# A change to a kernel

A Trainium2 kernel in Tile for eight cores. Each change is traced through the code before it is run; then its result is given, and at the end why.

## The inputs

From the reference program:

~~~python
kernel_name = 'mk_macaron_d1_jaxref_r8_fd63cd'
_drawn_inputs = setup_float32
def setup_float32(seed: int=0):
    np.random.seed(seed)
    _w = jnp.asarray
    def _L0_attn_setup():
        import jax, jax.numpy as jnp
        import numpy as np
        B, N, D = (2, 256, 128)
        H, FD, HD = (16, 16, 64)
        ENC = 64
        EPS = 1e-12
        RD = 4.0
        RRD = 2.0
        R2 = float(np.sqrt(2.0))
        def taylor_exp(x):
            x2 = (x[..., :, None] * x[..., None, :]).reshape(*x.shape[:-1], FD * FD) / R2
            return jnp.concatenate([jnp.ones_like(x[..., :1]), x / RRD, x2 / RD], axis=-1)
        key = jax.random.key(0)
        ks = jax.random.split(key, 7)
        s = 1.0 / np.sqrt(D)
        x = jax.random.normal(ks[0], (B, N, D), dtype=jnp.float32)
        Wq = jax.random.normal(ks[1], (H * FD, D), dtype=jnp.float32) * s
        Wk = jax.random.normal(ks[2], (H * FD, D), dtype=jnp.float32) * s
        Wv = jax.random.normal(ks[3], (H * HD, D), dtype=jnp.float32) * s
        Wk_enc = jax.random.normal(ks[4], (H * FD, D), dtype=jnp.float32) * s
        Wv_enc = jax.random.normal(ks[5], (H * HD, D), dtype=jnp.float32) * s
        Wout = jax.random.normal(ks[6], (D, H * HD), dtype=jnp.float32) * s
        return {'x': x, 'Wq': Wq, 'Wk': Wk, 'Wv': Wv, 'Wk_enc': Wk_enc, 'Wv_enc': Wv_enc, 'Wout': Wout}
    _L0_attn_in = _L0_attn_setup()
    def _L0_ffn_setup():
        import jax, jax.numpy as jnp
        import numpy as np
        from math import ceil
        CAPACITY_FACTOR = 2.0
        MIN_CAPACITY = 4
        key = jax.random.key(0)
        ks = jax.random.split(key, 4)
        B, S, D, Di, E = (4, 256, 128, 512, 8)
        x = jax.random.normal(ks[0], (B, S, D), dtype=jnp.float32)
        Wr = jax.random.normal(ks[1], (D, E), dtype=jnp.float32) * D ** (-0.5)
        W1 = jax.random.normal(ks[2], (E, D, Di), dtype=jnp.float32) * D ** (-0.5)
        b1 = jnp.zeros((E, Di), dtype=jnp.float32)
        W2 = jax.random.normal(ks[3], (E, Di, D), dtype=jnp.float32) * Di ** (-0.5)
        b2 = jnp.zeros((E, D), dtype=jnp.float32)
        return {'x': x, 'Wr': Wr, 'W1': W1, 'b1': b1, 'W2': W2, 'b2': b2}
    _L0_ffn_in = _L0_ffn_setup()
    _d = {'L0_attn_x': _L0_attn_in['x'], 'L0_attn_Wq': _L0_attn_in['Wq'], 'L0_attn_Wk': _L0_attn_in['Wk'], 'L0_attn_Wv': _L0_attn_in['Wv'], 'L0_attn_Wk_enc': _L0_attn_in['Wk_enc'], 'L0_attn_Wv_enc': _L0_attn_in['Wv_enc'], 'L0_attn_Wout': _L0_attn_in['Wout'], 'L0_ffn_Wr': _L0_ffn_in['Wr'], 'L0_ffn_W1': _L0_ffn_in['W1'], 'L0_ffn_b1': _L0_ffn_in['b1'], 'L0_ffn_W2': _L0_ffn_in['W2'], 'L0_ffn_b2': _L0_ffn_in['b2']}
    _x0 = _d['L0_attn_x']
    _d['L0_attn_x'] = jax.random.normal(jax.random.fold_in(jax.random.key(0), 1), (16, 256, 128), dtype=_x0.dtype)
    del _x0
    return _d
def setup_float32(seed=0):
    import zlib
    import numpy as np
    out = dict(_drawn_inputs(seed))
    spreads = {'L0_ffn_b1': (0.0, 0.1), 'L0_ffn_b2': (0.0, 0.1)}
    factors = {}
    for name, (base, spread) in spreads.items():
        noise = np.random.default_rng([zlib.crc32(name.encode()), seed]).standard_normal(out[name].shape)
        drawn = base * np.exp(spread * noise) if base else spread * noise
        out[name] = jnp.asarray(drawn.astype(out[name].dtype))
    for name, factor in factors.items():
        out[name] = (out[name] * factor).astype(out[name].dtype)
    return out
def setup_inputs():
    return {k: jnp.asarray(v).astype(jnp.bfloat16) for k, v in setup_float32(0).items()}
~~~

## The kernel

This version passes the check below.

~~~python
from contextlib import nullcontext
import numpy as np
import ml_dtypes
import concourse.bass as bass
from concourse import mybir
from concourse.libnrt import ArmIdentity, PhysicalAddress, get_dma_mask_from_physical
F32 = mybir.dt.float32
BF16 = mybir.dt.bfloat16
F16 = mybir.dt.float16
ACTF = mybir.ActivationFunctionType
ALU = mybir.AluOpType
AX = mybir.AxisListType
GROUPS = [list(range(8))]
NT = 16
ROUNDS = 5
HP = 400
CAP = 1024
def input_shard_spec():
    return {"L0_attn_x": (("core_a", "core_b", "hbm"), None, None)}
def _consts():
    bf = ml_dtypes.bfloat16
    p = np.arange(128)
    t = p % NT
    dif = np.eye(128)
    dif[127, :] -= 1.0
    cb = np.concatenate([np.eye(128), dif], 1).astype(np.float32).astype(bf)
    offs = [(t + 1) / 17.0 ** (r + 1) for r in range(ROUNDS)] + [0.0 * t]
    selt = (t[:, None] == np.arange(NT + 1)[None, :])
    upd = np.zeros((128, ROUNDS, NT + 1))
    for r in range(ROUNDS):
        upd[:, r, :NT] = -(17.0 ** -(r + 1))
        upd[:, r, NT] = NT * 17.0 ** -(r + 1) + offs[r + 1] - (offs[r] if r else 0.0)
    msk = np.stack([(p // 16) % 2 == 0, (p // 16) % 2 == 1], 1)
    cf = np.concatenate([np.eye(128), offs[0][:, None], msk, selt, upd.reshape(128, -1)], 1).astype(np.float32)
    return cb, cf
class Pump:
    def __init__(self):
        self.q = []
    def add(self, gen):
        self.q.append([gen, 0])
    def slot(self):
        for it in list(self.q):
            if it[1] > 0:
                it[1] -= 1
                continue
            try:
                n = next(it[0])
                it[1] = (n or 1) - 1
            except StopIteration:
                self.q.remove(it)
    def drain(self):
        while self.q:
            for it in self.q:
                it[1] = 0
            self.slot()
def kernel(tc, ins, outs):
    nc = tc.nc
    x_in = ins["L0_attn_x"]
    out = outs[0]
    V, S, G, T = nc.vector, nc.scalar, nc.gpsimd, nc.tensor
    with tc.sbuf_pool(name="cst", bufs=1) as cp, tc.sbuf_pool(name="wk", bufs=2) as wp, \
            tc.psum_pool(name="ps", bufs=2) as pp:
        def px_t(dt=F32, name="px"):
            return pp.tile([128, 512], dt, name=name, tag="px", bufs=2)
        def one(dt=F32, name="one"):
            return pp.tile([128, 512 if dt == F32 else 1024], dt, name=name, tag="one", bufs=2)
        def big(name="big"):
            return pp.tile([128, 512], F32, name=name, tag="big", bufs=3)
        def aux(dt=F32, name="aux"):
            return pp.tile([128, 512 if dt == F32 else 1024], dt, name=name, tag="aux", bufs=1)
        cb_, cf_ = _consts()
        xb = cp.tile([128, 4, 128], BF16, name="xb")
        nc.sync.dma_start(out=xb[:], in_=x_in[:, :, :].rearrange("b (c p) d -> p (b c) d", p=128))
        cb = cp.tile([128, 256], BF16, name="cb")
        S.dma_start(out=cb[:], in_=nc.inline_tensor(cb_, name="c_b")[:, :])
        wr = cp.tile([128, 8], BF16, name="wr")
        S.dma_start(out=wr[:], in_=ins["L0_ffn_Wr"][:, :])
        S.preload_act_table_set("gelu_and_others")
        cf = cp.tile(list(cf_.shape), F32, name="cf")
        nc.sync.dma_start(out=cf[:], in_=nc.inline_tensor(cf_, name="c_f")[:, :])
        w1 = cp.tile([128, 8, 512], BF16, name="w1")
        w1p = cp.tile([128, 8, 512], BF16, name="w1p")
        w2 = cp.tile([128, 8, 4, 128], BF16, name="w2")
        w1r = cp.tile([128, 6, 512], BF16, name="w1r")
        w1rs = ins["L0_ffn_W1"][:, 127:128, :].rearrange("e d h -> d e h").to_broadcast([128, 8, 512])
        w1s = ins["L0_ffn_W1"][:, :, :].rearrange("e d h -> d e h")
        w2s = ins["L0_ffn_W2"][:, :, :].rearrange("e (p c) d -> p e c d", c=4)
        nc.sync.dma_start(out=w1[:, 0:2], in_=w1s[:, 0:2])
        nc.sync.dma_start(out=w1p[127:128, :, :], in_=ins["L0_ffn_b1"][:, :])
        nc.sync.dma_start(out=w1[:, 2:4], in_=w1s[:, 2:4])
        nc.sync.dma_start(out=w2[:, 0:2], in_=w2s[:, 0:2])
        nc.sync.dma_start(out=w1r[:, 0:2], in_=w1rs[:, 2:4])
        nc.sync.dma_start(out=w1[:, 4:8], in_=w1s[:, 4:8])
        nc.sync.dma_start(out=w2[:, 2:4], in_=w2s[:, 2:4])
        nc.sync.dma_start(out=w1r[:, 2:6], in_=w1rs[:, 4:8])
        nc.sync.dma_start(out=w2[:, 4:8], in_=w2s[:, 4:8])
        identb, dif = cb[:, 0:128], cb[:, 128:256]
        identf = cf[:, 0:128]
        thr0 = cf[:, 128:129]
        mska = cf[:, 129:131]
        NU = ROUNDS * (NT + 1)
        warm = cp.tile([128, 512], BF16, name="warm")
        V.memset(warm[:], 1.0)
        nhalf = cp.tile([128, 4], F32, name="nhalf")
        V.memset(nhalf[:], -0.5)
        nones = cp.tile([128, 128], F32, name="nones")
        V.memset(nones[:], -1.0 / 128)
        hib = {}
        for f in (1, 2):
            for b in range(2):
                h = cp.tile([128, 2, 128], BF16, name="hi%d%d" % (f, b))
                G.memset(h[:, :, 127:128], 1.0)
                hib[f, b] = h
        gbp = [cp.tile([128, 128], BF16, name="gbp%d" % f) for f in range(2)]
        for f in range(2):
            G.memset(gbp[f][:], 0.0)
        def prep_w1(e, eng):
            p = px_t(name="pw")
            T.matmul(p[:], lhsT=dif, rhs=w1[:, e, :], start=True, stop=True)
            if eng is S:
                S.copy(w1p[0:127, e, :], p[0:127, :])
            else:
                V.tensor_copy(w1p[0:127, e, :], p[0:127, :])
        def sub_w1(e, ne):
            V.tensor_tensor(w1p[0:127, e:e + ne, :], w1[0:127, e:e + ne, :], w1r[0:127, e - 2:e - 2 + ne, :], ALU.subtract)
        def eng_last(eng):
            return [i for i in nc.cur_bb.bb.instructions if i.engine == eng][-1]
        def dve_last():
            return [i for i in nc.cur_bb.bb.instructions if i.engine == mybir.EngineType.DVE][-1]
        last = {}
        def stats(x, nm, b):
            st = wp.tile([128, 2, 6], F32, name=nm + "st", tag="st", bufs=2)
            mv = wp.tile([128, 2, 2], F32, name=nm + "mv", tag="mv", bufs=4)
            for k in range(2):
                V.bn_stats(st[:, k, :], x[:, 2 * b + k, :])
            for k in range(2):
                V.bn_aggr(mv[:, k, :], st[:, k, :])
            ve = wp.tile([128, 2], F32, name=nm + "ve", tag="ve", bufs=2)
            V.tensor_scalar(ve[:], mv[:, :, 1], 1e-5, None, ALU.add)
            rs = wp.tile([128, 2], F32, name=nm + "rs", tag="rs", bufs=4)
            last["pow"] = G.tensor_tensor(rs[:], ve[:], nhalf[:, 0:2], ALU.pow).ins
            return mv, rs
        def hi_of(x, nm, b, mv, rs, eng=None):
            hi = hib[1 if nm == "f1" else 2, b]
            for k in range(2):
                (eng or V).tensor_scalar(hi[:, k, 0:127], x[:, 2 * b + k, 0:127], mv[:, k, 0:1], rs[:, k:k + 1], ALU.subtract, ALU.mult)
            return hi
        def hi_T(hi, hiT, b):
            pt = one(BF16, name="pt")
            for k in range(2):
                T.transpose(pt[:, k * 128:(k + 1) * 128], hi[:, k, :], identb)
            V.tensor_copy(hiT[:, b * 256:(b + 1) * 256], pt[:, 0:256])
        def xhat1(x, nm, b, mv, rs, hiT):
            hi_T(hi_of(x, nm, b, mv, rs), hiT, b)
        wrc = cp.tile([128, 8], F32, name="wrc")
        def scores(nm, pl, b0, nb, rss, sc, scr):
            raw = pl.rearrange("p (b e) -> p b e", e=8)
            mx = wp.tile([128, nb], F32, name=nm + "mx", tag="mx", bufs=2)
            V.tensor_reduce(mx[:], raw, AX.X, ALU.max)
            lg = wp.tile([128, nb, 8], F32, name=nm + "lg", tag="lg", bufs=2)
            V.tensor_tensor(lg[:], raw, mx[:, :, None].to_broadcast([128, nb, 8]), ALU.subtract)
            for j, rs in enumerate(rss):
                V.tensor_tensor(lg[:, 2 * j:2 * j + 2], lg[:, 2 * j:2 * j + 2], rs[:, :, None].to_broadcast([128, 2, 8]), ALU.mult)
            th = wp.tile([128, nb, 8], F32, name=nm + "th", tag="th", bufs=2)
            S.activation(th[:], lg[:], ACTF.Tanh, scale=-0.5)
            V.tensor_scalar(th[:], th[:], 1.0, None, ALU.add)
            V.reciprocal(th[:], th[:])
            V.tensor_scalar(th[:], th[:], 2.0, -1.0, ALU.mult, ALU.add)
            sm = wp.tile([128, nb], F32, name=nm + "sm", tag="sm", bufs=2)
            V.tensor_reduce(sm[:], th[:], AX.X, ALU.add)
            V.reciprocal(sm[:], sm[:])
            for j in range(nb // 2):
                V.tensor_tensor(scr[:, b0 + 2 * j:b0 + 2 * j + 2], th[:, 2 * j:2 * j + 2, :, None].to_broadcast([128, 2, 8, NT]),
                                sm[:, 2 * j:2 * j + 2, None, None].to_broadcast([128, 2, 8, NT]), ALU.mult)
            V.tensor_tensor(sc[:, b0:b0 + nb, :], th[:],
                            sm[:, :, None].to_broadcast([128, nb, 8]), ALU.mult)
        def keyrep(nm, scr, kb, b):
            kT = one(name="kT")
            for k in range(2):
                T.transpose(kT[:, k * 128:(k + 1) * 128], scr[:, 2 * b + k].rearrange("p e t -> p (e t)"), identf)
            (S.copy if nm == "f2" and b == 0 else V.tensor_copy)(kb[:, b * 256:(b + 1) * 256], kT[:, 0:256])
        def pool_last():
            return [i for i in nc.cur_bb.bb.instructions if i.engine == mybir.EngineType.Pool][-1]
        def search(nm, sc, kb, gates, wait1, wait2):
            fi = 0 if nm == "f1" else 1
            if nm == "f1":
                yield 2
                with tc.issue_after([i for i in nc.cur_bb.bb.instructions if i.engine == mybir.EngineType.PE][-1]):
                    keyrep("f1", scr, kb1, 0)
                    keyrep("f1", scr, kb1, 1)
            vals = cp.tile([128, 512], F32, name=nm + "vals")
            with tc.collective(replica_groups=GROUPS, shared_outs=[vals[:]], sems=1) as cc:
                inc = cc.remote_dma_broadcast_einops(vals[:], kb[:], remote_sem=cc.sems[0],
                                                     rearrange="R (S t) n -> S (R t) n")
                cc.wait_inc(cc.sems[0], inc, acquire=[vals[:]])
            if nm == "f1":
                late_dmas()
            yield wait1
            upd = upds[fi]
            thr = thr0
            def count(thr):
                junk = wp.tile([128, 512], BF16, name=nm + "junk", tag="junk")
                cnt = wp.tile([128, 1], F16, name=nm + "cnt", tag="cnt")
                cnt_ins[0] = V.tensor_scalar(junk[:], vals[:], thr, None, ALU.is_ge, ALU.add, accum_out=cnt[:])
                return cnt
            cnt_ins = [None]
            n0 = len(nc.cur_bb.bb.instructions)
            with tc.issue_after(last["evac"]):
                cnt = count(thr)
            last["hold"] = [i for i in nc.cur_bb.bb.instructions[n0:] if i.engine == mybir.EngineType.DVE][0]
            if True:
                for r in range(ROUNDS):
                    pc = aux(name="pc")
                    yield 2 if r or nm == "f1" else 1
                    with tc.issue_after(eng_last(mybir.EngineType.PE)):
                        T.matmul(pc[:, 0:NT + 1], lhsT=cnt[:, 0:1].to_broadcast([128, 128]), rhs=selt[:], start=True, stop=True)
                    if r:
                        V.tensor_tensor(upd[:, r, NT:NT + 1], thr, upd[:, r, NT:NT + 1], ALU.add)
                    jk = wp.tile([128, NT + 1], F32, name=nm + "jk", tag="jk")
                    thrt = wp.tile([128, 1], F32, name=nm + "thr", tag="thr", bufs=3)
                    V.scalar_tensor_tensor(jk[:], pc[:, 0:NT + 1], CAP - 0.5, upd[:, r, :], ALU.is_lt, ALU.mult, accum_out=thrt[:])
                    thr = thrt[:, 0:1]
                    if r + 1 < ROUNDS:
                        cnt = count(thr)
            lov = thrt
            trecv = wp.tile([128, 8, 1], F32, name=nm + "trecv", tag="trecv")
            with tc.collective(replica_groups=GROUPS, shared_outs=[trecv[:]], sems=1) as cc:
                inc = cc.remote_dma_broadcast_einops(trecv[:], lov[:], remote_sem=cc.sems[0],
                                                     repeat="R p f -> S p R f")
                cc.wait_inc(cc.sems[0], inc, acquire=[trecv[:]])
            yield wait2
            yield from hp(gating(nm, fi, trecv, sc, gates))
        def gating(nm, fi, trecv, sc, gates):
            g = wp.tile([128, 4, 8], F32, name=nm + "g", tag="g")
            with tc.issue_after(last["evac"]):
                V.tensor_tensor(g[:], sc[:], trecv[:].rearrange("p r f -> p f r").to_broadcast([128, 4, 8]), ALU.is_ge)
            gf = wp.tile([128, 4, 8], F32, name=nm + "gf", tag="gf")
            V.scalar_tensor_tensor(gf[:], g[:], 0.5, sc[:], ALU.mult, ALU.mult)
            gb = gbp[fi]
            last["hold"] = V.tensor_copy(gb[:, 0:32], gf[:].rearrange("p b e -> p (b e)")).ins
            yield 1
            pg = aux(BF16, name="pg")
            with tc.issue_after(eng_last(mybir.EngineType.PE)):
                T.transpose(pg[:, 0:128], gb[:], identb)
            last["pehold"] = eng_last(mybir.EngineType.PE)
            gates["gf"] = gf
            for b in range(2 if nm == "f2" else 1):
                dg = wp.tile([128, 16, 128], BF16, name=nm + "dg", tag="dg%d" % b, bufs=1)
                gv = gf[:, 2 * b:2 * b + 2, :].rearrange("p k e -> p (k e)")
                nv, na = (0, 8) if b else (8, 0)
                if nm == "f1":
                    nv = 7
                G.affine_select(dg[:, nv:16 - na, :], gv[:, nv:16 - na, None].to_broadcast([128, 16 - nv - na, 128]), [[0, 16 - nv - na], [1, 128]],
                                ALU.is_equal, 0.0, base=0, channel_multiplier=-1)
                for j in range(16 - na, 16):
                    S.activation(dg[:, j, :], identb, ACTF.Copy, scale=gv[:, j:j + 1])
                for j in range(nv):
                    V.tensor_scalar(dg[:, j, :], identb, gv[:, j:j + 1], None, ALU.mult)
                    if b == 0 and j == (6 if nm == 'f1' else 2):
                        gT = wp.tile([128, 128], BF16, name=nm + "gT", tag="gT")
                        V.tensor_copy(gT[:], pg[:, 0:128])
                        gates["gT"] = gT
                yield 2
                gates["dg%d" % b] = dg
        def hp(gen):
            while True:
                with tc.high_priority(offset=HP):
                    try:
                        n = next(gen)
                    except StopIteration:
                        return
                yield n
        def combine(nm, b, gates, xes, x, x_out):
            while "dg%d" % b not in gates or len(xes[b]) < 8:
                yield 1
            pa = (aux if b else one)(name="pa")
            T.matmul(pa[:, 0:256], lhsT=gates["gT"][:], rhs=b2bd[:, b * 256:(b + 1) * 256],
                     start=True, stop=False, skip_group_check=True)
            dg = gates["dg%d" % b]
            for e in range(8):
                for k in range(2):
                    T.matmul(pa[:, k * 128:(k + 1) * 128], lhsT=dg[:, k * 8 + e, :], rhs=xes[b][e][:, k * 128:(k + 1) * 128],
                             start=False, stop=e == 7, skip_group_check=True)
            last["pehold"] = eng_last(mybir.EngineType.PE)
            last["hold"] = V.tensor_tensor(x_out[:, 2 * b:2 * b + 2, :].rearrange("p b d -> p (b d)"), pa[:, 0:256],
                                           x[:, 2 * b:2 * b + 2, :].rearrange("p b d -> p (b d)"), ALU.add).ins
        units = [(b, e) for b in range(2) for e in range(8)]
        def ffn_main(nm, hiT, xes, pump, hook=None):
            ph = {}
            hs = {}
            def w1m(u):
                b, e = units[u]
                if hook:
                    hook(u)
                h = wp.tile([128, 4, 256], BF16, name=nm + "h", tag="h", bufs=3)
                hold = last.pop("pehold", None)
                for cc in range(2):
                    p = big()
                    for c in range(2):
                        with tc.issue_after(hold) if hold is not None else nullcontext():
                          T.matmul(p[:, c * 256:(c + 1) * 256], lhsT=w1p[:, e, 2 * cc + c::4], rhs=hiT[:, b * 256:(b + 1) * 256],
                                 start=True, stop=True)
                    S.activation(h[:, 2 * cc:2 * cc + 2].rearrange("p c t -> p (c t)"), p[:], ACTF.Gelu)
                hs[u] = h
            w1m(0)
            for u in range(16):
                b, e = units[u]
                if u + 1 < 16:
                    w1m(u + 1)
                pump.slot()
                h = hs.pop(u)
                px = px_t()
                for k in range(2):
                    for c in range(4):
                        T.matmul(px[:, k * 128:(k + 1) * 128], lhsT=h[:, c, k * 128:(k + 1) * 128], rhs=w2[:, e, c, :],
                                 start=(c == 0), stop=(c == 3))
                with tc.issue_after(last["hold"]) if last.get("hold") is not None else nullcontext():
                    if nm == "f1" and b and "x1" in gates1:
                        acc1(e, px)
                        xes[b].append(None)
                    else:
                        xe = wp.tile([128, 256], BF16, name=nm + "xe", tag="xe", bufs=16)
                        if nm == "f2" and u in (3, 5, 7):
                            S.copy(xe[:], px[:, 0:256])
                        else:
                            last["evac"] = V.tensor_copy(xe[:], px[:, 0:256]).ins
                        xes[b].append(xe)
                last["hold"] = None
                pump.slot()
        def zero(t, sl=None):
            ap = t[:].bitcast(F32)
            G.memset(ap, 0.0)
        b2bd = cp.tile([128, 512], BF16, name="b2bd")
        zero(b2bd)
        wqn = cp.tile([128, 2, 128], BF16, name="wqn")
        wkn = cp.tile([128, 2, 128], BF16, name="wkn")
        wken = cp.tile([128, 2, 128], BF16, name="wken")
        wvn = cp.tile([128, 8, 128], BF16, name="wvn")
        wven = cp.tile([128, 8, 128], BF16, name="wven")
        won = cp.tile([128, 8, 128], BF16, name="won")
        for tl, k in ((wqn, "Wq"), (wkn, "Wk"), (wken, "Wk_enc")):
            nc.sync.dma_start(out=tl[:], in_=ins["L0_attn_" + k][:, :].rearrange("(p c) d -> p c d", c=2))
        def late_dmas():
            with tc.issue_after(pool_last()):
                G.memset(wven[0:1, 0, 0:2], 0.0)
                zero(qpt[1])
                for e in every:
                    G.memset(e[:].rearrange("p r d -> p (r d)").bitcast(F32), 0.0)
            first = nc.sync.dma_start(out=wven[:], in_=ins["L0_attn_Wv_enc"][:, :].rearrange("(p c) d -> p c d", c=8)).ins
            with tc.issue_after(first):
                nc.sync.dma_start(out=wvn[:], in_=ins["L0_attn_Wv"][:, :].rearrange("(p c) d -> p c d", c=8))
                nc.sync.dma_start(out=won[:], in_=ins["L0_attn_Wout"][:, :].rearrange("d (c h) -> d c h", c=8))
                for b in range(4):
                    nc.sync.dma_start(out=b2bd[8 * b:8 * b + 8, b * 128:(b + 1) * 128], in_=ins["L0_ffn_b2"][:, :])
        every = [cp.tile([128, 8, 256], BF16, name="every%d" % b) for b in range(2)]
        vt = cp.tile([128, 4, 16, 65], BF16, name="vt")
        vbdt = cp.tile([128, 2080], BF16, name="vbd")
        vbd = vbdt[:].rearrange("p (b r s e) -> p b r s e", b=2, r=8, s=2)
        G.memset(vt[:, :, :, 64:65], 1.0)
        zero(vbdt)
        for s in range(2):
            G.memset(vbd[64 * s:64 * s + 64, :, :, s, 64:65], 1.0)
        x1 = cp.tile([128, 4, 128], F32, name="x1")
        x2 = cp.tile([128, 4, 128], F32, name="x2")
        x3 = cp.tile([128, 4, 128], BF16, name="x3")
        hiT1 = cp.tile([128, 512], BF16, name="hiT1")
        hiT2 = cp.tile([128, 512], BF16, name="hiT2")
        xT = cp.tile([128, 512], F32, name="xT")
        xTb = cp.tile([128, 512], BF16, name="xTb")
        wr3 = cp.tile([128, 3, 8], BF16, name="wr3")
        wrt = cp.tile([128, 8], F32, name="wrt")
        sc1 = cp.tile([128, 4, 8], F32, name="sc1")
        sc2 = cp.tile([128, 4, 8], F32, name="sc2")
        kb1 = cp.tile([128, 512], F32, name="kb1")
        scr = cp.tile([128, 4, 8, NT], F32, name="scr")
        kb2 = cp.tile([128, 512], F32, name="kb2")
        selt = cp.tile([128, NT + 1], F16, name="selt")
        upds = [cp.tile([128, ROUNDS, NT + 1], F32, name="upd%d" % f) for f in range(2)]
        wrf = cp.tile([128, 8], F32, name="wrf")
        def dummy(n):
            for _ in range(n):
                T.matmul(pwm[:, 0:512], lhsT=warm[:, 0:128], rhs=warm[:], start=True, stop=True)
        pwm = big(name="pwm")
        with tc.manual_schedule(engines={mybir.EngineType.PE, mybir.EngineType.DVE, mybir.EngineType.Activation}):
            dummy(6)
            st0 = stats(xb, "f1", 0)
            pt = one(BF16, name="ptx")
            for b in range(4):
                T.transpose(pt[:, b * 128:(b + 1) * 128], xb[:, b, :], identb)
            S.copy(xTb[:], pt[:, 0:512])
            V.tensor_copy(wrf[:], wr[:])
            st1 = stats(xb, "f1", 1)
            ps = one(name="pse")
            T.matmul(ps[:, 0:8], lhsT=nones[:], rhs=wrf[:], start=True, stop=True)
            prep_w1(0, S)
            V.tensor_tensor(wrc[:], ps[:, 0:8], wrf[:], ALU.add)
            V.tensor_copy(wr3[:, 0, :], wrc[:])
            V.tensor_tensor(wrt[:], wrc[:], wr3[:, 0, :], ALU.subtract)
            hi0 = hi_of(xb, "f1", 0, *st0)
            V.tensor_copy(wr3[:, 1, :], wrt[:])
            V.tensor_tensor(wr3[:, 2, :], wrt[:], wr3[:, 1, :], ALU.subtract)
            dummy(1)
            hi_T(hi0, hiT1, 0)
            pl = px_t(name="pl")
            for b in range(4):
                for j in range(3):
                    T.matmul(pl[:, b * 8:(b + 1) * 8], lhsT=xTb[:, b * 128:(b + 1) * 128], rhs=wr3[:, j, :], start=j == 0, stop=j == 2)
            prep_w1(1, S)
        with tc.issue_after(last["pow"]):
            G.tensor_copy(selt[:], cf[:, 131:132 + NT])
            for u in upds:
                G.tensor_copy(u[:].rearrange("p r j -> p (r j)"), cf[:, 132 + NT:132 + NT + NU])
        with tc.high_priority():
            scores("f1", pl[:, 0:32], 0, 4, [st0[1], st1[1]], sc1, scr)
        xhat1(xb, "f1", 1, *st1, hiT1)
        wqT = cp.tile([128, 256], BF16, name="wqT")
        wkT = cp.tile([128, 256], BF16, name="wkT")
        wkeT = cp.tile([128, 256], BF16, name="wkeT")
        wvT = cp.tile([128, 1024], BF16, name="wvT")
        wveT = cp.tile([128, 1024], BF16, name="wveT")
        woT = cp.tile([128, 8, 128], BF16, name="woT")
        def weights():
            yield 11
            for src, dst, n in ((wqn, wqT, 2), (wkn, wkT, 2), (wken, wkeT, 2), (wvn, wvT, 8), (wven, wveT, 8), (won, None, 8)):
                p = one(BF16, name="pwt")
                for j in range(n):
                    T.transpose(p[:, j * 128:(j + 1) * 128], src[:, j, :], identb)
                pv = p[:, 0:n * 128].rearrange("d (c p) -> d c p", c=n)
                if dst is None:
                    S.copy(woT[:], pv)
                else:
                    S.copy(dst[:].rearrange("d (p c) -> d c p", c=n), pv)
                yield 2
        q3 = cp.tile([128, 2, 2, 3, 256], BF16, name="q3")
        qpt = [cp.tile([128, 6144], BF16, name="qpad%d" % b) for b in range(2)]
        qpad = [q[:].rearrange("p (g i s n) -> p g i s n", g=2, i=4, s=3) for q in qpt]
        with tc.issue_after(last["pow"]):
            zero(qpt[0])
        kT_ = cp.tile([128, 2, 2, 256], BF16, name="kT_")
        kez = cp.tile([128, 2, 2, 2, 64], BF16, name="kez")
        xaT = cp.tile([128, 512], BF16, name="xaT")
        x1p = cp.tile([128, 4, 128], F32, name="x1p")
        def attn_in(b):
            mv, rs = stats(x1, "at", b)
            yield 2
            xa = wp.tile([128, 2, 128], BF16, name="xa", tag="hi", bufs=2)
            for k in range(2):
                V.tensor_scalar(xa[:, k, :], x1[:, 2 * b + k, :], mv[:, k, 0:1], rs[:, k:k + 1], ALU.subtract, ALU.mult)
            yield 1
            pt = one(BF16, name="pt")
            for k in range(2):
                T.transpose(pt[:, k * 128:(k + 1) * 128], xa[:, k, :], identb)
            xt = xaT[:, b * 256:(b + 1) * 256]
            V.tensor_copy(xt, pt[:, 0:256])
            xt2 = wp.tile([128, 2, 64], BF16, name="xt2", tag="xt2", bufs=2)
            V.tensor_copy(xt2[:], pt[:, None, 0:64].to_broadcast([128, 2, 64]))
            yield 1
            p = one(name="pq")
            for g in range(2):
                T.matmul(p[:, g * 256:(g + 1) * 256], lhsT=wqT[:, g * 128:(g + 1) * 128], rhs=xt, start=True, stop=True)
            S.copy(q3[:, b, :, 2, :], p[:].rearrange("p (g n) -> p g n", g=2))
            p = one(name="pke")
            for g in range(2):
                T.matmul(p[:, g * 64:(g + 1) * 64], lhsT=wkeT[:, g * 128:(g + 1) * 128], rhs=xt[:, 0:64], start=True, stop=True)
            for s in range(2):
                S.activation(kez[:, b, :, s, :], p[:, 0:128].rearrange("p (g n) -> p g n", g=2), ACTF.Copy, scale=mska[:, s:s + 1])
            yield 1
            for s in range(2):
                V.tensor_scalar(q3[:, b, :, s, :], q3[:, b, :, 2, :], mska[:, s:s + 1], None, ALU.mult)
            for i in range(4):
                sl = slice(32 * i, 32 * i + 32)
                if b == 0 and i < 2:
                    V.tensor_copy(qpad[b][sl, 0, i], q3[sl, b, 0])
                    dm = nc.sync.dma_start(out=qpad[b][sl, 1, i], in_=q3[sl, b, 1]).ins
                else:
                    dm = nc.sync.dma_start(out=qpad[b][sl, :, i], in_=q3[sl, b]).ins
            p = one(name="pk_")
            for g in range(2):
                T.matmul(p[:, g * 256:(g + 1) * 256], lhsT=wkT[:, g * 128:(g + 1) * 128], rhs=xt, start=True, stop=True)
            S.copy(kT_[:, b], p[:].rearrange("p (g n) -> p g n", g=2))
            with tc.issue_after(dm):
                for n in range(2):
                    for c in range(2):
                        nc.sync.dma_start(out=x1p[64 * n:64 * n + 64, 2 * b + c, :], in_=x1[c::2, 2 * b + n, :])
            for hf in range(2):
                yield 1
                for k in range(2):
                    p = one(name="pv")
                    T.matmul(p[:], lhsT=xt[:, k * 128:(k + 1) * 128], rhs=wvT[:, hf * 512:(hf + 1) * 512], start=True, stop=True)
                    f = S.copy
                    f(vt[:, 2 * b + k, hf * 8:hf * 8 + 8, 0:64], p[:].rearrange("p (h d) -> p h d", d=64))
                p = one(name="pve")
                T.matmul(p[:], lhsT=xt2[:].rearrange("p s n -> p (s n)"), rhs=wveT[:, hf * 512:(hf + 1) * 512], start=True, stop=True)
                for s in range(2):
                    f = S.copy if s else V.tensor_copy
                    f(vbd[64 * s:64 * s + 64, b, hf * 4:hf * 4 + 4, s, 0:64],
                      p[64 * s:64 * s + 64, :].rearrange("p (r s e) -> p r s e", s=2, e=64)[:, :, s, :])
            ready.add(b)
        ready = set()
        ynT = [cp.tile([128, 8, 2, 128], BF16, name="ynT%d" % b) for b in range(2)]
        def attn_S(b, pr):
            g, i = divmod(pr, 4)
            q = qpad[b][:, g, i]
            P = wp.tile([128, 1024], BF16, name="P", tag="P", bufs=4)
            ps = big(name="psx")
            T.matmul(ps[:], lhsT=kT_[:, b, g, 0:128], rhs=q[:, 0:2, :].rearrange("p s n -> p (s n)"), start=True, stop=True)
            S.activation(P[:, 0:512], ps[:], ACTF.Square, scale=0.25, bias=1.0)
            ps = big(name="psy")
            pv = ps[:].rearrange("p (s n) -> p s n", s=2)
            T.matmul(pv[:, :, 0:128], lhsT=kT_[:, b, g, 128:256], rhs=q[:, 0:2, 128:256], start=True, stop=True)
            T.matmul(pv[:, :, 128:256], lhsT=kez[:, b, g].rearrange("p s n -> p (s n)"),
                     rhs=q[:, 2, :].rearrange("p (s n) -> p s n", s=2), start=True, stop=True)
            S.activation(P[:, 512:1024], ps[:], ACTF.Square, scale=0.25, bias=1.0)
            V.tensor_scalar(P[:], P[:], 1.0, None, ALU.add)
            dv = P[:].rearrange("p (j n) -> p j n", j=4)[:, :, 0:128]
            G.affine_select(dv, dv, [[0, 4], [1, 128]], ALU.is_ge, 0.0, base=0, channel_multiplier=-1)
            return P
        def attn_AV(b, pr, P):
            py = px_t(name="py")
            va = vt[:, 2 * b, 2 * pr:2 * pr + 2, :]
            vc = vt[:, 2 * b + 1, 2 * pr:2 * pr + 2, :]
            ve = vbd[:, b, pr].rearrange("p h e -> p (h e)")
            T.matmul(py[:, 0:130], lhsT=P[:, 640:768], rhs=ve, start=True, stop=False, skip_group_check=True)
            for s in range(2):
                T.matmul(py[:, s * 65:s * 65 + 65], lhsT=P[:, s * 256:s * 256 + 128], rhs=va[:, s, :], start=False, stop=s == 1,
                         skip_group_check=True)
            T.matmul(py[:, 130:260], lhsT=P[:, 896:1024], rhs=ve, start=True, stop=False, skip_group_check=True)
            for s in range(2):
                o = py[:, 130 + s * 65:195 + s * 65]
                T.matmul(o, lhsT=P[:, s * 256 + 128:s * 256 + 256], rhs=va[:, s, :], start=False, stop=False, skip_group_check=True)
                T.matmul(o, lhsT=P[:, 512 + s * 256:640 + s * 256], rhs=vc[:, s, :], start=False, stop=s == 1, skip_group_check=True)
            yv = py[:, 0:260].rearrange("p (h e) -> p h e", e=65)
            zz = wp.tile([128, 4], F32, name="zz", tag="zz")
            V.tensor_scalar(zz[:], yv[:, :, 64], 2e-12, None, ALU.add)
            V.reciprocal(zz[:], zz[:])
            yn = wp.tile([128, 4, 64], BF16, name="yn", tag="yn", bufs=3)
            V.tensor_tensor(yn[:], yv[:, :, 0:64], zz[:, :, None].to_broadcast([128, 4, 64]), ALU.mult)
            return yn
        pyts = {}
        def attn_T(b, pr, yn):
            if pr % 2 == 0:
                pyts[b] = aux(BF16, name="pyt")
            pyt = pyts[b]
            o = (pr % 2) * 256
            for n in range(2):
                T.transpose(pyt[:, o + n * 128:o + (n + 1) * 128], yn[:, 2 * n:2 * n + 2, :].rearrange("p h e -> p (h e)"), identb)
            if pr % 2:
                (S.copy if pr % 4 == 3 else V.tensor_copy)(ynT[b][:, pr - 1:pr + 1].rearrange("p r n t -> p (r n t)"), pyt[:, 0:512])
        def attn_out(b):
            po = one(name="po")
            for n in range(2):
                for pr in range(8):
                    T.matmul(po[:, n * 128:(n + 1) * 128], lhsT=ynT[b][:, pr].rearrange("p n t -> p (n t)")[:, n::2], rhs=woT[:, pr, :], start=pr == 0, stop=pr == 7)
            V.tensor_tensor(x2[:, 2 * b:2 * b + 2, :].rearrange("p b d -> p (b d)"), po[:, 0:256],
                            x1p[:, 2 * b:2 * b + 2, :].rearrange("p b d -> p (b d)"), ALU.add)
        f2s = {}
        def ffn2_in(b):
            mv, rs = stats(x2, "f2", b)
            f2s[b] = rs
            pt = one(name="ptf")
            for k in range(2):
                T.transpose(pt[:, k * 128:(k + 1) * 128], x2[:, 2 * b + k, :], identf)
            S.copy(xT[:, b * 256:(b + 1) * 256], pt[:, 0:256])
            return mv, rs
        def ffn2_hi(b, mv, rs):
            hi = hi_of(x2, "f2", b, mv, rs)
            hi_T(hi, hiT2, b)
        def ffn2_key(b):
            pl = one(name="pl2")
            for k in range(2):
                T.matmul(pl[:, k * 8:(k + 1) * 8], lhsT=xT[:, (2 * b + k) * 128:(2 * b + k + 1) * 128], rhs=wrc[:], start=True, stop=True)
            scores("f2", pl[:, 0:16], 2 * b, 2, [f2s[b]], sc2, scr)
        pump = Pump()
        xes1 = [[], []]
        gates1 = {}
        def hook1(u):
            e = {0: 2, 1: 3, 3: 4, 4: 5, 5: 6, 6: 7}.get(u)
            if e:
                with tc.issue_after(dve_last()):
                    sub_w1(e, 1)
        def acc1(e, src):
            gf = gates1["gf"]
            for k in range(2):
                V.scalar_tensor_tensor(x1[:, 2 + k, :], src[:, k * 128:(k + 1) * 128], gf[:, 2 + k, e:e + 1], x1[:, 2 + k, :],
                                       ALU.mult, ALU.add)
        def att_prep(b):
            if b == 0:
                yield from combine("f1", b, gates1, xes1, xb, x1)
            else:
                while "gT" not in gates1:
                    yield 1
                yield 4
                pa = aux(name="pa")
                T.matmul(pa[:, 0:256], lhsT=gates1["gT"][:], rhs=b2bd[:, 256:512], start=True, stop=True)
                V.tensor_tensor(x1[:, 2:4, :].rearrange("p b d -> p (b d)"), pa[:, 0:256],
                                xb[:, 2:4, :].rearrange("p b d -> p (b d)"), ALU.add)
                gates1["x1"] = 1
                for e in range(len(xes1[1])):
                    acc1(e, xes1[1][e])
                    yield 1
                while len(xes1[1]) < 8:
                    yield 1
            yield from attn_in(b)
        pump.add(search("f1", sc1, kb1, gates1, 4, 4))
        pump.add(weights())
        pump.add(hp(att_prep(0)))
        pump.add(hp(att_prep(1)))
        ffn_main("f1", hiT1, xes1, pump, hook1)
        while 0 not in ready:
            pump.slot()
        seq = [(b, pr) for b in range(2) for pr in range(8)]
        Ps, yns = {}, {}
        def f2prep0():
            m0 = ffn2_in(0)
            yield 3
            with tc.issue_after(dve_last()):
                hi = hi_of(x2, "f2", 0, *m0)
            yield 1
            hi_T(hi, hiT2, 0)
        def step(t):
            if t < len(seq):
                b, pr = seq[t]
                while b not in ready:
                    pump.slot()
                Ps[t] = attn_S(b, pr)
            if 0 <= t - 2 < len(seq):
                b, pr = seq[t - 2]
                yns[t - 2] = attn_AV(b, pr, Ps.pop(t - 2))
            if 0 <= t - 4 < len(seq):
                b, pr = seq[t - 4]
                attn_T(b, pr, yns.pop(t - 4))
                if (b, pr) == (0, 7):
                    attn_out(0)
                    pump.add(f2prep0())
        for t in range(len(seq)):
            step(t)
            pump.slot()
        pump.drain()
        xes2 = [[], []]
        gates2 = {}
        if True:
            for t in range(len(seq), len(seq) + 4):
                step(t)
                if t == len(seq):
                    ffn2_key(0)
            attn_out(1)
            keyrep("f2", scr, kb2, 0)
            m1 = ffn2_in(1)
            ffn2_key(1)
            hi = hi_of(x2, "f2", 1, *m1)
            pump.drain()
        def f2bg():
            yield 6
            hi_T(hi, hiT2, 1)
            yield 5
            keyrep("f2", scr, kb2, 1)
            yield from search("f2", sc2, kb2, gates2, 4, 4)
        ov = out[:, :, :].rearrange("(r b) (p c) d -> p r b (c d)", p=128, b=2)
        def finish(b):
            yield from combine("f2", b, gates2, xes2, x2, x3)
        pump.add(f2bg())
        pump.add(hp(finish(0)))
        ffn_main("f2", hiT2, xes2, pump)
        pump.drain()
        pump.add(finish(1))
        pump.drain()
        phys = {}
        for k in range(128):
            phys[ArmIdentity(k, n=128).logical] = k
        with tc.collective(replica_groups=GROUPS, shared_outs=[e[:] for e in every], sems=2) as cc:
            for arm in tc.SwitchCoreId([mybir.EngineType.Pool], n=128):
                r = arm.logical % 8
                root = phys[arm.logical - r]
                pa_ = PhysicalAddress.from_phys(root)
                for b in range(2):
                    cc.remote_dma(every[b][:, r, :], x3[:, 2 * b:2 * b + 2, :].rearrange("p b d -> p (b d)"),
                                  remote_sem=cc.sems[b], pid=pa_.pnc, routing_id=pa_.rid,
                                  dma_engine_mask=get_dma_mask_from_physical(arm.pa.phys, root))
                if r == 0:
                    for b in range(2):
                        inc = sum(bin(get_dma_mask_from_physical(phys[arm.logical + q], root)).count("1") for q in range(8))
                        cc.wait_inc(cc.sems[b], inc, acquire=[every[b][:]])
        for b in range(2):
            nc.sync.dma_start(out=ov[:, :, b], in_=every[b][:])
~~~

## The check

Each version is built for the chip and then run in the instruction-level simulator with its race detector on. The run must end, and the outputs must be finite and agree with the reference within bounds. A version can fail by a data race, a semaphore race, a deadlock, NaN or inf, wrong values, a read of memory that it has not written, or a refusal by the build. The simulator fills memory that was never written with NaN and refuses most reads of bytes that still belong to an earlier tile. Tile gives a tile its slot at its first write; tiles of one tag take their slots in the order in which the code first writes them, while other ready work may be reordered; a deadlock over slots is found when the kernel is built.

## Change 1, to the kernel above

~~~diff
--- before.py
+++ after.py
@@ -16,7 +16,9 @@
 HP = 400
 CAP = 1024
 def input_shard_spec():
-    return {"L0_attn_x": (("core_a", "core_b", "hbm"), None, None)}
+    c8 = ("core_a", "core_b", "hbm")
+    return {"L0_attn_x": (c8, None, None), "L0_attn_Wq": (c8, None), "L0_attn_Wk": (c8, None), "L0_attn_Wk_enc": (c8, None),
+            "L0_attn_Wv": (c8, None), "L0_attn_Wv_enc": (c8, None), "L0_attn_Wout": (None, c8)}
 def _consts():
     bf = ml_dtypes.bfloat16
     p = np.arange(128)
@@ -88,6 +90,11 @@
         nc.sync.dma_start(out=w1[:, 0:2], in_=w1s[:, 0:2])
         nc.sync.dma_start(out=w1p[127:128, :, :], in_=ins["L0_ffn_b1"][:, :])
         nc.sync.dma_start(out=w1[:, 2:4], in_=w1s[:, 2:4])
+        wnat = cp.tile([128, 4, 128], BF16, name="wnat")
+        for j, k in enumerate(("Wv", "Wv_enc", "Wout")):
+            nc.sync.dma_start(out=wnat[:, j, :], in_=ins["L0_attn_" + k][:, :])
+        for j, k in enumerate(("Wq", "Wk", "Wk_enc")):
+            nc.sync.dma_start(out=wnat[32 * j:32 * j + 32, 3, :], in_=ins["L0_attn_" + k][:, :])
         nc.sync.dma_start(out=w2[:, 0:2], in_=w2s[:, 0:2])
         nc.sync.dma_start(out=w1r[:, 0:2], in_=w1rs[:, 2:4])
         nc.sync.dma_start(out=w1[:, 4:8], in_=w1s[:, 4:8])
@@ -195,6 +202,7 @@
                 cc.wait_inc(cc.sems[0], inc, acquire=[vals[:]])
             if nm == "f1":
                 late_dmas()
+                gather_weights()
             yield wait1
             upd = upds[fi]
             thr = thr0
@@ -332,26 +340,13 @@
             G.memset(ap, 0.0)
         b2bd = cp.tile([128, 512], BF16, name="b2bd")
         zero(b2bd)
-        wqn = cp.tile([128, 2, 128], BF16, name="wqn")
-        wkn = cp.tile([128, 2, 128], BF16, name="wkn")
-        wken = cp.tile([128, 2, 128], BF16, name="wken")
-        wvn = cp.tile([128, 8, 128], BF16, name="wvn")
-        wven = cp.tile([128, 8, 128], BF16, name="wven")
-        won = cp.tile([128, 8, 128], BF16, name="won")
-        for tl, k in ((wqn, "Wq"), (wkn, "Wk"), (wken, "Wk_enc")):
-            nc.sync.dma_start(out=tl[:], in_=ins["L0_attn_" + k][:, :].rearrange("(p c) d -> p c d", c=2))
         def late_dmas():
             with tc.issue_after(pool_last()):
-                G.memset(wven[0:1, 0, 0:2], 0.0)
                 zero(qpt[1])
                 for e in every:
                     G.memset(e[:].rearrange("p r d -> p (r d)").bitcast(F32), 0.0)
-            first = nc.sync.dma_start(out=wven[:], in_=ins["L0_attn_Wv_enc"][:, :].rearrange("(p c) d -> p c d", c=8)).ins
-            with tc.issue_after(first):
-                nc.sync.dma_start(out=wvn[:], in_=ins["L0_attn_Wv"][:, :].rearrange("(p c) d -> p c d", c=8))
-                nc.sync.dma_start(out=won[:], in_=ins["L0_attn_Wout"][:, :].rearrange("d (c h) -> d c h", c=8))
-                for b in range(4):
-                    nc.sync.dma_start(out=b2bd[8 * b:8 * b + 8, b * 128:(b + 1) * 128], in_=ins["L0_ffn_b2"][:, :])
+            for b in range(4):
+                nc.sync.dma_start(out=b2bd[8 * b:8 * b + 8, b * 128:(b + 1) * 128], in_=ins["L0_ffn_b2"][:, :])
         every = [cp.tile([128, 8, 256], BF16, name="every%d" % b) for b in range(2)]
         vt = cp.tile([128, 4, 16, 65], BF16, name="vt")
         vbdt = cp.tile([128, 2080], BF16, name="vbd")
@@ -413,24 +408,21 @@
         with tc.high_priority():
             scores("f1", pl[:, 0:32], 0, 4, [st0[1], st1[1]], sc1, scr)
         xhat1(xb, "f1", 1, *st1, hiT1)
-        wqT = cp.tile([128, 256], BF16, name="wqT")
-        wkT = cp.tile([128, 256], BF16, name="wkT")
-        wkeT = cp.tile([128, 256], BF16, name="wkeT")
-        wvT = cp.tile([128, 1024], BF16, name="wvT")
-        wveT = cp.tile([128, 1024], BF16, name="wveT")
-        woT = cp.tile([128, 8, 128], BF16, name="woT")
+        wmine = cp.tile([128, 480], BF16, name="wmine")
+        wall = cp.tile([128, 8, 480], BF16, name="wall")
+        wqk = cp.tile([128, 3, 256], BF16, name="wqk")
         def weights():
-            yield 11
-            for src, dst, n in ((wqn, wqT, 2), (wkn, wkT, 2), (wken, wkeT, 2), (wvn, wvT, 8), (wven, wveT, 8), (won, None, 8)):
-                p = one(BF16, name="pwt")
-                for j in range(n):
-                    T.transpose(p[:, j * 128:(j + 1) * 128], src[:, j, :], identb)
-                pv = p[:, 0:n * 128].rearrange("d (c p) -> d c p", c=n)
-                if dst is None:
-                    S.copy(woT[:], pv)
-                else:
-                    S.copy(dst[:].rearrange("d (p c) -> d c p", c=n), pv)
-                yield 2
+            yield 2
+            p = one(BF16, name="pwt")
+            for j in range(4):
+                n = 96 if j == 3 else 128
+                T.transpose(p[:, j * 128:j * 128 + n], wnat[0:n, j, :], identb[0:n, 0:n])
+            V.tensor_copy(wmine[:], p[:, 0:480])
+        def gather_weights():
+            with tc.collective(replica_groups=GROUPS, shared_outs=[wall[:]], sems=1) as cc:
+                inc = cc.remote_dma_broadcast_einops(wall[:], wmine[:], remote_sem=cc.sems[0], repeat="R p f -> S p R f")
+                cc.wait_inc(cc.sems[0], inc, acquire=[wall[:]])
+            G.tensor_copy(wqk[:].rearrange("p j (r c) -> p j r c", r=8), wall[:, :, 384:480].rearrange("p r (j c) -> p j r c", j=3))
         q3 = cp.tile([128, 2, 2, 3, 256], BF16, name="q3")
         qpt = [cp.tile([128, 6144], BF16, name="qpad%d" % b) for b in range(2)]
         qpad = [q[:].rearrange("p (g i s n) -> p g i s n", g=2, i=4, s=3) for q in qpt]
@@ -457,11 +449,11 @@
             yield 1
             p = one(name="pq")
             for g in range(2):
-                T.matmul(p[:, g * 256:(g + 1) * 256], lhsT=wqT[:, g * 128:(g + 1) * 128], rhs=xt, start=True, stop=True)
+                T.matmul(p[:, g * 256:(g + 1) * 256], lhsT=wqk[:, 0, g * 128:(g + 1) * 128], rhs=xt, start=True, stop=True)
             S.copy(q3[:, b, :, 2, :], p[:].rearrange("p (g n) -> p g n", g=2))
             p = one(name="pke")
             for g in range(2):
-                T.matmul(p[:, g * 64:(g + 1) * 64], lhsT=wkeT[:, g * 128:(g + 1) * 128], rhs=xt[:, 0:64], start=True, stop=True)
+                T.matmul(p[:, g * 64:(g + 1) * 64], lhsT=wqk[:, 2, g * 128:(g + 1) * 128], rhs=xt[:, 0:64], start=True, stop=True)
             for s in range(2):
                 S.activation(kez[:, b, :, s, :], p[:, 0:128].rearrange("p (g n) -> p g n", g=2), ACTF.Copy, scale=mska[:, s:s + 1])
             yield 1
@@ -476,7 +468,7 @@
                     dm = nc.sync.dma_start(out=qpad[b][sl, :, i], in_=q3[sl, b]).ins
             p = one(name="pk_")
             for g in range(2):
-                T.matmul(p[:, g * 256:(g + 1) * 256], lhsT=wkT[:, g * 128:(g + 1) * 128], rhs=xt, start=True, stop=True)
+                T.matmul(p[:, g * 256:(g + 1) * 256], lhsT=wqk[:, 1, g * 128:(g + 1) * 128], rhs=xt, start=True, stop=True)
             S.copy(kT_[:, b], p[:].rearrange("p (g n) -> p g n", g=2))
             with tc.issue_after(dm):
                 for n in range(2):
@@ -486,11 +478,11 @@
                 yield 1
                 for k in range(2):
                     p = one(name="pv")
-                    T.matmul(p[:], lhsT=xt[:, k * 128:(k + 1) * 128], rhs=wvT[:, hf * 512:(hf + 1) * 512], start=True, stop=True)
+                    T.matmul(p[:], lhsT=xt[:, k * 128:(k + 1) * 128], rhs=wall[:, 4 * hf:4 * hf + 4, 0:128], start=True, stop=True)
                     f = S.copy
                     f(vt[:, 2 * b + k, hf * 8:hf * 8 + 8, 0:64], p[:].rearrange("p (h d) -> p h d", d=64))
                 p = one(name="pve")
-                T.matmul(p[:], lhsT=xt2[:].rearrange("p s n -> p (s n)"), rhs=wveT[:, hf * 512:(hf + 1) * 512], start=True, stop=True)
+                T.matmul(p[:], lhsT=xt2[:].rearrange("p s n -> p (s n)"), rhs=wall[:, 4 * hf:4 * hf + 4, 128:256], start=True, stop=True)
                 for s in range(2):
                     f = S.copy if s else V.tensor_copy
                     f(vbd[64 * s:64 * s + 64, b, hf * 4:hf * 4 + 4, s, 0:64],
@@ -550,7 +542,7 @@
             po = one(name="po")
             for n in range(2):
                 for pr in range(8):
-                    T.matmul(po[:, n * 128:(n + 1) * 128], lhsT=ynT[b][:, pr].rearrange("p n t -> p (n t)")[:, n::2], rhs=woT[:, pr, :], start=pr == 0, stop=pr == 7)
+                    T.matmul(po[:, n * 128:(n + 1) * 128], lhsT=ynT[b][:, pr].rearrange("p n t -> p (n t)")[:, n::2], rhs=wall[:, pr, 256:384], start=pr == 0, stop=pr == 7)
             V.tensor_tensor(x2[:, 2 * b:2 * b + 2, :].rearrange("p b d -> p (b d)"), po[:, 0:256],
                             x1p[:, 2 * b:2 * b + 2, :].rearrange("p b d -> p (b d)"), ALU.add)
         f2s = {}
~~~

### Trace

1. Hunks in order.
 - `input_shard_spec`: six attention weights become per-core shards: Wq/Wk/Wk_enc [32,128], Wv/Wv_enc [128,128], Wout [128,128].
 - Loads: new `wnat` [128,4,128] BF16, six sync DMAs.
 - `search`: after `late_dmas()`, a call `gather_weights()`.
 - Old native tiles, their loads, and the `wven` memset and `first` edge are removed; the `b2bd` loads remain.
 - `weights()`: new `wmine` [128,480], `wall` [128,8,480], `wqk` [128,3,256]; `yield 2`, four transposes into a `one` tile, one copy. `gather_weights` is a collective with one semaphore plus a Pool copy.
 - Consumers: `wqk` replaces `wqT`, `wkT` and `wkeT`; slices of `wall` replace `wvT`, `wveT` and `woT`.

2. Shards. Wq has H*FD = 256 rows, so 32 per core. Wv has 1024 rows, so 128 per core. Wout has 1024 columns, so 128 per core. `wnat[:, j, :]` for j = 0..2 takes [128,128]. `wnat[32 * j:32 * j + 32, 3, :]` takes partitions 0..31, 32..63 and 64..95. Partitions 96..127 of plane 3 stay unwritten. Does anything read them? For j = 3, n = 96 and the transpose reads `wnat[0:n, j, :]` with `identb[0:n, 0:n]`, so it stops at partition 95. Closed by `n = 96 if j == 3 else 128`.

3. PSUM. `one(BF16)` is 1024 two-byte columns, 2048 bytes, one bank. The four outputs cover columns 0..127, 128..255, 256..383 and 384..479, so `p[:, 0:480]` is fully written. By the Trainium skill's PSUM page, a transpose of 2-byte elements overwrites in pairs; these runs are unit-step, of even length, at word-aligned starts, so each element lands at its own address. The copy is VectorE from PSUM to SBUF, which is legal.

4. Layout.
 - For core r, `wmine[:, 0:128]` is the transpose of Wv rows 128r..128r+127. `wall[:, 4 * hf:4 * hf + 4, 0:128]` strings cores 4hf..4hf+3 into columns hf*512..hf*512+511, as `wvT` had; the encoder plane sits at 128..255 in the same way.
 - Wout's shard transposed gives [h, d] for chunk r, matching `woT[:, pr, :]`.
 - Plane 3 holds Q at 384..415, K at 416..447 and K_enc at 448..479. The copy into `wqk` maps column r*32 + c of j to `wall[:, r, 384 + 32j + c]`. Indices j = 0, 2 and 1 in the consumers are Q, K_enc and K. Values are right if `wall` is right.

5. The rhs `wall[:, 4 * hf:4 * hf + 4, 0:128]` is [128,4,128] against an output `p[:]` of [128,512]. Is that legal? Element counts are equal, 512 fp32, one bank, and partitions come from dim 0 only. Whether the builder demands equal ranks is not in the printed lines. It stays a small open risk.

6. SBUF. Removed per partition: native tiles 3*512 + 3*2048 = 7680 bytes and transposed tiles another 7680. Added: wnat 1024, wmine 960, wall 7680, wqk 1536, total 11200. The use shrinks.

7. Removed block. `G.memset(wven[0:1, 0, 0:2], 0.0)` paced the `wven` DMA, and `issue_after(first)` queued the others behind it. The `b2bd` loads now follow `zero(b2bd)` only, which is the overlapping write that Tile tracks. `wven`, `wvn` and `won` have no remaining reader, as the old `weights()` loop is gone. Closed.

8. Who writes `wmine` before `gather_weights()` reads it? The writer is `V.tensor_copy(wmine[:], p[:, 0:480])` in `weights()`. The reader is `cc.remote_dma_broadcast_einops(wall[:], wmine[:], ...)`, emitted in `search`. Both are pumped generators, so the order follows from `Pump.slot`. The queue is filled by `pump.add(search("f1", ...))`, then `pump.add(weights())`, and no `slot()` runs before `ffn_main`.

9. Slots by hand, with `it[1] = (n or 1) - 1`.
 - Slot 1: `search` runs to `yield 2` under `if nm == "f1"`, so its count becomes 1. `weights` runs to its own `yield 2`, count 1.
 - Slot 2: both counts fall to 0 through `it[1] -= 1; continue`.
 - Slot 3: `for it in list(self.q)` takes `search` first. It emits both `keyrep` calls, the `vals` collective, `late_dmas()` and then `gather_weights()`, and only afterwards reaches `yield wait1`. The broadcast of `wmine` is traced here. Then the same slot takes `weights`, which emits the transposes and the write of `wmine`.
 So the read is emitted before the only write, by one position in the queue.

10. Could scheduling repair this? Tile records dependencies in the order in which instructions are traced. A read traced before the write has no producer to wait for; the later write is at most held behind the read. `search` is added without `hp`, and a priority would not create the missing edge anyway. Is there another writer of `wmine`? The diff contains one `tensor_copy` into it and no memset. Could the pump have advanced `weights` an extra slot earlier? Both generators enter at the same time, and both first yields are 2. So the suspicion stands on every core and schedule: the broadcast sources bytes never written, and the tile has not had its slot from a first write.

11. Remaining places. `wall` is written by the collective under `shared_outs=[wall[:]]` with `acquire=[wall[:]]`, and the `G.tensor_copy` reads it after that wait, SBUF to SBUF on GpSimd, legal. The attention matmuls are emitted much later, after `att_prep(0)` reaches `attn_in`, so `wall` and `wqk` have their writers ahead of them. The collective has its own semaphore `cc.sems[0]` and one increment count, so no other wait shares it. If the read were tolerated, the fill would carry NaN through `wall` into q, k and v, but the illegal read precedes that.

12. Weighing. The certain fault is step 9: `gather_weights()` reads `wmine` in slot 3 ahead of `V.tensor_copy(wmine[:], ...)` in the same slot. It does not depend on timing. The rank question of step 5 is only possible. A build refusal because the tile has no slot, or NaN seen downstream, are alternative faces of the same fault. The forecast is a read of memory that was never written.

Verdict before the run: it reads memory that it has not written, or goes out of bounds (chance of passing: 3 in 100).

### Result

The version read memory that it had not written, or went out of bounds.

~~~text
concourse.bass_interp.WorkerFailure: Worker process crashed during simulation: 1 (exit code 1), 7 (exit code 1)
Worker 1 raised RuntimeError: Attempt to read data for sbuf tensor wmine_275 (id: 60) accessed memory that's uninitialized
(The other workers' errors are in this exception's `raised`, and on stderr.)
~~~

## Trying a fix

Step 9 found this fault. The message's `wmine_275` is the tile `wmine`: `gather_weights()` is traced in slot 3, ahead of the only write of `wmine`. The repair must trace that write first; shortening the first wait of `weights()` puts it in slot 2 and leaves `search` untouched.

~~~diff
--- before.py
+++ after.py
@@ -413,5 +413,5 @@
         wqk = cp.tile([128, 3, 256], BF16, name="wqk")
         def weights():
-            yield 2
+            yield 1
             p = one(BF16, name="pwt")
             for j in range(4):
~~~

With `yield 1` the count of `weights()` becomes 0, so slot 2 traces the transposes and the copy into `wmine`; `search` traces the broadcast in slot 3 and waits for that copy. The `pwt` tile now takes its `one` slot before the two `kT` tiles, and its evacuation depends on neither. The build already accepted the matmul ranks. Values from `wall`, or a race on it, could still show, since the first fault hid them; the layout in step 4 speaks against wrong values. Chance of passing: 88 in 100.

The patched version passed the check.

The pass confirms that tracing the copy into `wmine` one slot earlier gives the broadcast its producer, and it bears out the layout of step 4 and the operand of step 5. The patch cures the fault and keeps the whole change, though the lead is a single slot that rests on two yield counts. The patched version was not run on a chip.

## Why change 1 failed

The deciding rule is that Tile takes dependencies in the order of tracing: a read traced before the only write has no producer to wait for, and the later write is ordered behind it. Before the change, `yield 11` held `weights()` back to slot 12, after `search` had traced the late loads in slot 3, and no send read its output.

A chip would be harmed: the code sends unwritten SBUF bytes into `wall`, hence into q, k, v and the output projection. Not run on a chip.

The trace in hindsight. Step 9 decided the case and holds, as do step 8 on the writer and the reader, and step 10 on the absence of another writer. Step 6's sums also recount: 15360 bytes removed and 11200 added per partition.

Step 5 left the rank of `wall[:, 4 * hf:4 * hf + 4, 0:128]` as a possible refusal. The failing version was built and reached the simulator with that operand, and the patched version keeps it and passes. Step 12's alternative, a build refusal for a tile without a slot, did not occur either: the simulator refused the read.

To carry over. When a change makes one pumped generator produce a tile that another one reads or sends, count the yields slot by slot, including queue order within a slot, and confirm that the write is traced before the read.
